# A change to a kernel

A Trainium2 kernel in raw Bass. Each change is traced through the code before it is run; then its result is given, and at the end why.

## The inputs

From the reference program:

~~~python
kernel_name = 'mk_conv_preact_d2_conv_nchw256_r2_8e9379'
~~~

The reference program's inputs, by name, type and shape:

~~~text
x: float32 [16, 128, 32, 32]
L0_conv_router_w: float32 [8, 256]
L0_conv_fused_w: float32 [1024, 16, 3, 3]
L0_conv_shared_w: float32 [128, 16, 1, 1]
L0_conv_gn_shared_g: float32 [128]
L0_conv_gn_shared_b: float32 [128]
L0_conv_expert_g: float32 [8, 128]
L0_conv_expert_b: float32 [8, 128]
L1_conv_qkv_w: float32 [384, 128]
L1_conv_qkv_b: float32 [384]
L1_conv_proj_w: float32 [128, 128]
L1_conv_proj_b: float32 [128]
L1_conv_cpb_w1: float32 [128, 2]
L1_conv_cpb_b1: float32 [128]
L1_conv_cpb_w2: float32 [8, 128]
L1_conv_dw_w: float32 [128, 1, 7, 7]
~~~

## The kernel

This version passes the check below. Parts that the changes do not touch are left out, as marked.

~~~python
from contextlib import ExitStack
import concourse.bass as bass
from concourse import mybir
F32 = mybir.dt.float32
F16 = mybir.dt.float16
BF16 = mybir.dt.bfloat16
I32 = mybir.dt.int32
U32 = mybir.dt.uint32
ALU = mybir.AluOpType
ACT = mybir.ActivationFunctionType
AX = mybir.AxisListType
B, C, H, W = 16, 128, 32, 32
PIX = H * W
HALF = PIX // 2
E = 8
TOP = 2
QD = 32
Q = C // QD
HEADS, HD = 8, 16
WS = 8
TOK = WS * WS
ROWS = H // WS
WROW = PIX // ROWS
PAIRS = (PIX // TOK) // 2
PAD = 3
HP = H + 2 * PAD
DWK = 7
TAP_RING = 3
HANK = 64
SLOT = B * HP
EPS = 1e-5
BN = float(1.0 / (1.0 + 1e-5) ** 0.5)
REL = 2 * WS - 1
GC = C // E
SH = 2 * 3 * GC
WPAD = W + 2
RUN = H * WPAD + W
WQ, WK, WV, WP, WSH = (C * n for n in range(5))
RWM = 5 * C
RWS = RWM + E
CW2 = RWS + E
EXG = CW2 + HEADS
EXB = EXG + E
VEC = EXB + E
SHG, SHB, BQ, BK, BV, BP = range(VEC, VEC + 6)
WCOLS = VEC + 6
AV4, AV16, OM = 0, C, 2 * C
PM = 2 * C + QD
CCOLS = PM + 2
ID, ID2, SEL, EYE, ONE, TBL = 0, C, 2 * C, 2 * C + 4 * C, 2 * C + 4 * C + B, 2 * C + 4 * C + B + C
TABLE = WS * REL * WS
TCOLS = TBL + TABLE
G_CONV, G_QKV, G_IMAGE = 6, 8, 16
SM_SETUP, SM_IMAGE = 4, PAIRS + 2
P_QK = 2
P_Y = 3
P_X = 5
SEMS = """
w_loaded x_loaded0 x_loaded1 x_loaded2 x_loaded3
setup_dve setup_act setup_pe setup_pool
xin_loaded xn_saved rows_loaded xn_done chosen chosen_w g_ready
y_copied bn_done aggr_done squares_done sums_done sm_ready setup_read group_read group_square group_var
rstd_done coef_scale coef_shift coefs_done silu_done sum_shared sum_first xr_done
xw_done xr_saved x1_loaded q_hi k_hi q_lo k_lo q_saved k_split k_split_hi k_saved stacked0 stacked1
v_done v_turned v_hi vt_done vt_saved vp_done s_ready s_max mx_done c_hi c_lo ct_done st_ready exp_done pv_done
recip_done o_done acc_done acc_saved
tap_zero tap_loaded0 tap_loaded1 tap_loaded2 tap_hi tap_lo tap_ready dw_ready dw_copied pe_turned acc_loaded out_done stored settled_sp settled_pool settled_dve
""".split()
def program(nc, x, wa, wx, dw, l1, cst, tmp, out):
    with ExitStack() as ctx:
        def sb(name, shape, dt=F32):
            return ctx.enter_context(nc.sbuf_tensor(name, shape, dt))
        def bank(name):
            return ctx.enter_context(nc.psum_tensor(name, [C, 512], F32))
        vt = sb("vt", [C, QD * SLOT])
        vt16 = vt[:, :].bitcast(F16).rearrange("p (i b c y) -> p i b c y", i=2, b=B, c=QD)
        pe_t = vt[:, :].rearrange("p (i b c y) -> p i b c y", i=2, b=B, c=QD)[:, :, :, :, 0:H // 2]
        vst = sb("vst", [C, 2, QD, HP], F16)
        xall = vt[:, 0:B * PIX].rearrange("p (b n) -> p b n", b=B)
        xsh = sb("xsh", [SH, TOP, H + 1, WPAD])
        y = sb("y", [C, 3, PIX])
        tc = y[:, :, :].rearrange("p k n -> p (k n)")
        xin = sb("xin", [C, PIX])
        xn = sb("xn", [C, H + 2, WPAD])
        xr = sb("xr", [C, PIX])
        x1 = sb("x1", [C, PIX])
        xw = sb("xw", [C, PIX])
        vn = sb("vn", [C, PIX])
        vtmp = sb("vtmp", [C, PIX])
        o = sb("o", [C, PIX])
        qhl = sb("qhl", [C, 2, PIX], F16)
        khl = sb("khl", [C, 2, PIX], F16)
        kpar = sb("kpar", [C, 2, 2 * PAIRS, 2, TOK], F16)
        stack = sb("stack", [C, 3 * Q * PIX // 2])
        qs = stack[:, 0:Q * PIX // 2].bitcast(F16).rearrange("p (i n) -> p i n", i=Q)
        ks = stack[:, Q * PIX // 2:].bitcast(F16).rearrange("p (i n) -> p i n", i=Q)
        TAPS = 2 * DWK * 2 * QD
        taps = stack[:, 0:TAP_RING * TAPS].rearrange("p (s n) -> p s n", s=TAP_RING)
        taps16 = stack[:, TAP_RING * TAPS:2 * TAP_RING * TAPS].bitcast(F16).rearrange("p (s t n) -> p s t n", s=TAP_RING, t=2)
        pt = sb("pt", [C, 2, 2, Q, TOK])
        vp = sb("vp", [C, 2 * PAIRS, Q, QD])
        wsel = sb("wsel", [SH, TOP, 2 * C])
        w = sb("w", [C, WCOLS])
        cc = sb("cc", [C, CCOLS])
        bias = sb("bias", [C, Q * C], F16)
        sel = sb("sel", [C, Q * C], BF16)
        ident2 = sb("ident2", [C, C], F16)
        identb = sb("identb", [C, C], BF16)
        rec = sb("rec", [C, WROW])
        gn0 = sb("gn0", [C, 2, B])
        route = sb("route", [C, B, 4])
        rnum = sb("rnum", [1, B * 4], I32)
        st = sb("st", [C, 6, 6])
        mv = sb("mv", [C, 3, 2])
        sq = sb("sq", [C, 3])
        gs = sb("gs", [C, 3, 2])
        var = sb("var", [C, 3])
        rstd = sb("rstd", [C, 3])
        power = sb("power", [C, 2, 2 * B])
        gb = sb("gb", [C, 2, 3])
        coef = sb("coef", [C, 2, 3])
        shift = sb("shift", [C, 3])
        coef2 = sb("coef2", [C, 2])
        mx = sb("mx", [C, HEADS])
        cm = sb("cm", [C, 2 * HEADS], BF16)
        ct = sb("ct", [C, C], BF16)
        btot = sb("btot", [C, 1])
        sst = sb("sst", [C, 2 * B, 6])
        smv = sb("smv", [C, B, 2])
        ssq = sb("ssq", [C, B])
        sva = sb("sva", [C, B])
        sgs = sb("sgs", [C, B, 2])
        srs = sb("srs", [C, 2 * B])
        rs = sb("rs", [B, 64])
        rb = sb("rb", [B, B, 4])
        ri = sb("ri", [B, 8], U32)
        l1s = sb("l1s", [3, C])
        hb = o[:, 0:TABLE]
        free = [y[:, n, :] for n in range(3)] + [xin[:, :], xr[:, :], x1[:, :], xw[:, :], o[:, :]]
        free += [t[:, :, :].rearrange("p t n -> p (t n)").bitcast(F32) for t in (qhl, khl)]
        free.append(pt[:, :, :, :, :].rearrange("p s w i n -> p (s w i n)"))
        free.append(xn[:, :, :].rearrange("p h w -> p (h w)")[:, 0:PIX])
        for t in (kpar[:, :, :, :, :].rearrange("p t w a m -> p (t w a m)").bitcast(F32),
                  vp[:, :, :, :].rearrange("p w i c -> p (w i c)")):
            free += [t[:, 0:PIX], t[:, PIX:2 * PIX]]
        acc = free[0:B]
        g = [bank("g0"), bank("g1")]
        sbk = [bank("s0"), bank("s1")]
        tbk = [bank("t0"), bank("t1")]
        pvb = bank("pv")
        sm = bank("sm")
        smb = sm[:, :].bitcast(BF16)
        xs = nc.dram_tensor("xs", [C, (H + 2) * WPAD], F32).ap()
        sq_d = nc.dram_tensor("sq_d", [2, C, PIX], F16).ap()
        sk_d = nc.dram_tensor("sk_d", [2, C, 2 * PIX], F16).ap()
        acc_d = nc.dram_tensor("acc_d", [B, C, PIX], F32).ap()
        sem = {n: ctx.enter_context(nc.semaphore(n)) for n in SEMS}
        tap_loaded = [sem[f"tap_loaded{n}"] for n in range(TAP_RING)]
        stacked = [sem["stacked0"], sem["stacked1"]]
        x_loaded = [sem[f"x_loaded{n}"] for n in range(4)]
        def use_base(b):
            last = isinstance(b, int) and b == B - 1
            return 2 * G_CONV + G_QKV + G_IMAGE * b - (G_CONV if last else 0)
        def conv_use(j):
            if isinstance(j, int) and j < 2:
                return (G_CONV + G_QKV) * j
            return use_base(j - 2)
        def qkv_use(j):
            if isinstance(j, int) and j == 0:
                return G_CONV
            last = isinstance(j, int) and j == B - 1
            return use_base(j - 1) + (0 if last else G_CONV)
        def proj_use(b):
            if isinstance(b, int) and b >= B - 2:
                return use_base(b) + (G_QKV if b == B - 2 else 0)
            return use_base(b) + G_CONV + G_QKV
        LAST_USE = proj_use(B - 1) + 2
        def small_slots(b):
            names = [f"max{p}" for p in range(PAIRS)]
            if not (isinstance(b, int) and b >= B - 2):
                names.insert(P_Y + 1, "gn_y")
                names.append("gn_x")
            return {n: k for k, n in enumerate(names)}
        def sm_use(b, name):
            before = SM_IMAGE * b - (2 if isinstance(b, int) and b == B - 1 else 0)
            return SM_SETUP + 5 + small_slots(b)[name] + before
        def images(eng, step):
            step(0, True, True, True)
            with eng.Fori(1, B - 3) as b:
                step(b, True, True, True)
            step(B - 3, True, True, False)
            step(B - 2, True, False, False)
            step(B - 1, False, False, False)
        block = ctx.enter_context(nc.Block())
        @block.sync
        def _(sp):
# ... lines 197 to 232 left out
            def image_acc(b):
                return acc_d[b] if isinstance(b, int) else acc_d[bass.ds(b, 1)].rearrange("b c n -> c (b n)")
            def save_xr(j):
                sp.wait_ge(sem["xr_done"], j + 1)
                sp.sem_inc(sem["settled_sp"], 1)
                sp.dma_start(image_acc(j), xr[:, :]).then_inc(sem["xr_saved"], 16)
            def load_x1(b):
                sp.wait_ge(sem["acc_saved"], 16 * b)
                sp.sem_inc(sem["settled_sp"], 1)
                sp.wait_ge(sem["xr_saved"], 16 * b + 16)
                sp.sem_inc(sem["settled_sp"], 1)
                sp.dma_start(x1[:, :], image_acc(b)).then_inc(sem["x1_loaded"], 16)
            def place_v(b):
                sp.wait_ge(sem["vt_done"], b + 1)
                sp.sem_inc(sem["settled_sp"], 1)
                images16 = vt[:, :].bitcast(F16).rearrange("p (i n) -> p i n", i=2)
                for part in range(2):
                    for i in range(2):
                        dst = images16[C // 2 * part:C // 2 * (part + 1), i, bass.ds(b * QD * HP, QD * HP)]
                        src = vst[C // 2 * i:C // 2 * (i + 1), part, :, :].rearrange("p c y -> p (c y)")
                        sp.dma_start(dst, src).then_inc(sem["vt_saved"], 16)
            def save_acc(b):
                sp.wait_ge(sem["acc_done"], 2 * b + 2)
                sp.sem_inc(sem["settled_sp"], 1)
                sp.dma_start(image_acc(b), x1[:, :]).then_inc(sem["acc_saved"], 16)
            def step(b, has1, has2, has3):
                place_v(b)
                load_x1(b)
                if has1:
                    save_qk(b + 1)
                    stack_qk(b + 1, 0)
                if has2:
                    save_xr(b + 2)
                if has1:
                    stack_qk(b + 1, 1)
                save_acc(b)
# ... lines 269 to 287 left out
        def _(pool):
# ... lines 289 to 315 left out
            def load_x(j):
                if not (isinstance(j, int) and j == 0):
                    pool.wait_ge(sem["sum_shared"], j)
                    pool.sem_inc(sem["settled_pool"], 1)
                src = x[j] if isinstance(j, int) else x[bass.ds(j, 1)]
                src = src.rearrange("c h w -> c (h w)") if isinstance(j, int) else src.rearrange("b c h w -> c (b h w)")
                pool.dma_start(xin[:, :], src).then_inc(sem["xin_loaded"], 16)
            def load_rows(j):
                pool.wait_ge(sem["xn_saved"], 16 * j + 16)
                pool.sem_inc(sem["settled_pool"], 1)
                for k in range(TOP):
                    e = pool.value_load(rnum[0:1, bass.ds(4 * j + 2 + k, 1)], min_val=0, max_val=E - 1)
                    size = (H + 2) * WPAD
                    for s in range(2):
                        src = bass.AP(xs.tensor, e * (GC * size) + s * WPAD, [[1, 3], [size, GC], [1, RUN]])
                        dst = xsh[SH // 2 * s:SH // 2 * (s + 1), k, :, :].rearrange("p h w -> p (h w)")[:, 0:RUN]
                        pool.dma_start(dst, src).then_inc(sem["rows_loaded"], 16)
            def rsqrt(j, n, count):
                pool.wait_ge(sem["group_var"], 2 * j + n + 1)
                nc.gpsimd.tensor_tensor(rstd[:, 0:count], var[:, 0:count], power[:, 0, 0:count],
                                        ALU.pow).then_inc(sem["rstd_done"], 1)
            def step(b, has1, has2, has3):
                pool.wait_ge(sem["v_turned"], b + 1)
                pool.sem_inc(sem["settled_pool"], 1)
# ... lines 340 to 345 left out
                nc.gpsimd.tensor_tensor(rows[:, 1], src, rows[:, 0], ALU.subtract).then_inc(sem["vt_done"], 1)
                if has2:
                    rsqrt(b + 2, 0, 3)
                if has3:
                    choose(b + 3)
                    load_x(b + 3)
                if has3:
                    load_rows(b + 3)
                if has2:
                    rsqrt(b + 2, 1, 1)
            load_x(0)
            choose(0)
            load_rows(0)
            rsqrt(0, 0, 3)
            choose(1)
            load_x(1)
            rsqrt(0, 1, 1)
            load_rows(1)
            rsqrt(1, 0, 3)
            choose(2)
            load_x(2)
            rsqrt(1, 1, 1)
            load_rows(2)
            images(pool, step)
            pool.wait_ge(sem["st_ready"], B * PAIRS)
            pool.memset(stack[:, 0:TAP_RING * TAPS], 0.0).then_inc(sem["tap_zero"], 1)
        @block.scalar
        def _(act):
            act.wait_ge(sem["setup_pe"], 1)
            act.activation(hb[:, 0:TABLE // 2], tbk[0][:, 0:TABLE // 2], ACT.Silu, scale=BN)
            act.activation(hb[:, TABLE // 2:], sbk[0][:, 0:TABLE // 2], ACT.Silu, scale=BN).then_inc(sem["setup_act"], 1)
            act.wait_ge(sem["setup_pe"], 2)
            act.activation(xw[:, 0:512], tbk[1][:, :], ACT.Sigmoid, scale=BN).then_inc(sem["setup_act"], 1)
            for n in range(2):
                act.wait_ge(sem["setup_dve"], (14, 19)[n])
                act.activation(rs[:, 8:16], rs[:, 0:8], ACT.Exp, bias=rs[:, 16:17],
                               accum_out=rs[:, 17:18]).then_inc(sem["setup_act"], 1)
            def normalise(j):
                act.wait_ge(sem["xin_loaded"], 16 * j + 16)
                if isinstance(j, int) and j == 0:
                    act.wait_ge(sem["setup_dve"], 9)
                    act.wait_ge(sem["setup_pool"], 1)
                    sc, sh = gn0[:, 0, 0:1], gn0[:, 1, 0:1]
                else:
                    act.wait_ge(sem["xn_saved"], 16 * j)
                    act.wait_ge(sem["g_ready"], conv_use(j - 1) + G_CONV)
                    sc, sh = gn0[:, 0, bass.ds(j, 1)], gn0[:, 1, bass.ds(j, 1)]
                act.activation(xn[:, 1:H + 1, 1:W + 1], xin[:, :].rearrange("p (y x) -> p y x", x=W), ACT.Identity, bias=sh, scale=sc).then_inc(sem["xn_done"], 1)
                act.wait_ge(sem["xn_done"], j + 1)
                if not (isinstance(j, int) and j == 0):
                    act.wait_ge(sem["rows_loaded"], 32 * TOP * j)
                act.dma_start(xs, xn[:, :, :].rearrange("p h w -> p (h w)")).then_inc(sem["xn_saved"], 16)
            def copy_y(j, k):
                u = conv_use(j)
                if k == 0:
                    if isinstance(j, int) and j == 0:
                        act.wait_ge(sem["setup_dve"], 33)
                    else:
                        act.wait_ge(sem["xr_done"], j)
                for h in range(2):
                    act.wait_ge(sem["g_ready"], u + 2 * k + h + 1)
                    act.activation(y[:, k, h * HALF:(h + 1) * HALF], g[h][:, :],
                                   ACT.Identity).then_inc(sem["y_copied"], 1)
            def silu(j, k):
                act.wait_ge(sem["coefs_done"], j + 1)
                act.activation(y[:, k, :], y[:, k, :], ACT.Silu, bias=coef[:, 1, k:k + 1],
                               scale=coef[:, 0, k:k + 1]).then_inc(sem["silu_done"], 1)
            def window(j):
                act.wait_ge(sem["coef_shift"], 2 * j + 2)
                if not (isinstance(j, int) and j == 0):
                    act.wait_ge(sem["g_ready"], qkv_use(j - 1) + G_QKV)
                else:
                    act.wait_ge(sem["setup_dve"], 33)
                src = xr[:, :].rearrange("p (wy r wx c) -> p wy r wx c", wy=ROWS, r=WS, wx=ROWS)
                dst = xw[:, :].rearrange("p (wy wx r c) -> p wy r wx c", wy=ROWS, r=WS, wx=ROWS)
                for wy in range(ROWS):
                    last = act.activation(dst[:, wy], src[:, wy], ACT.Identity, bias=coef2[:, 1:2],
                                          scale=coef2[:, 0:1])
                last.then_inc(sem["xw_done"], 1)
            def high_qk(b, n):
                dst, col, used, each, hi = ((qhl, BQ, "q_saved", 16, "q_hi"), (khl, BK, "k_split", 1, "k_hi"))[n]
                act.wait_ge(sem[used], each * b)
                for h in range(2):
                    act.wait_ge(sem["g_ready"], qkv_use(b) + 2 * n + h + 1)
                    act.activation(dst[:, 0, h * HALF:(h + 1) * HALF], g[h][:, :], ACT.Identity,
                                   bias=w[:, col:col + 1]).then_inc(sem[hi], 1)
            def part_k(b):
                act.wait_ge(sem["k_hi"], 2 * b + 2)
                act.wait_ge(sem["k_saved"], 16 * b)
                for par in range(2):
                    last = act.activation(kpar[:, 0, :, par, :], khl[:, 0, :].rearrange("p (w m) -> p w m", m=TOK),
                                          ACT.Identity, scale=cc[:, PM + par:PM + par + 1])
                last.then_inc(sem["k_split_hi"], 1)
            def v_out(b):
                u = qkv_use(b)
                act.wait_ge(sem["v_turned"], b)
                for h in range(2):
                    act.wait_ge(sem["g_ready"], u + 4 + h + 1)
                    act.activation(vn[:, h * HALF:(h + 1) * HALF], g[h][:, :], ACT.Identity,
                                   bias=w[:, BV:BV + 1]).then_inc(sem["v_done"], 1)
                act.wait_ge(sem["pv_done"], PAIRS * b)
                for h in range(2):
                    act.wait_ge(sem["g_ready"], u + 6 + h + 1)
                    for par in range(2):
                        rows = slice(TOK * par, TOK * par + TOK)
                        act.activation(vp[rows, PAIRS * h:PAIRS * (h + 1), :, HD * par:HD * par + HD],
                                       g[h][rows, :].rearrange("p (w i c) -> p w i c", w=PAIRS, i=Q),
                                       ACT.Identity).then_inc(sem["vp_done"], 1)
            def exponential(b, p):
                s = PAIRS * b + p
                act.wait_ge(sem["st_ready"], s + 1)
                act.wait_ge(sem["pv_done"], PAIRS * b + max(p - 1, 0))
                act.activation(pt[:, p % 2].rearrange("p w i n -> p (w i n)"), tbk[p % 2][:, :],
                               ACT.Exp).then_inc(sem["exp_done"], 1)
            def step(b, has1, has2, has3):
                if has2:
                    copy_y(b + 2, 0)
                for p in range(PAIRS):
                    if has2 and p == P_Y + 1:
                        for k in range(3):
                            silu(b + 2, k)
                    if has3 and p == PAIRS - 1:
                        normalise(b + 3)
                    exponential(b, p)
                    if has1 and p in (P_QK, P_QK + 1):
                        high_qk(b + 1, p - P_QK)
                    if has1 and p == P_QK + 1:
                        part_k(b + 1)
                    if has1 and p == 0:
                        window(b + 1)
                    if has2 and p < TOP:
                        copy_y(b + 2, p + 1)
                if has1:
                    v_out(b + 1)
            normalise(0)
            for k in range(3):
                copy_y(0, k)
            for k in range(3):
                silu(0, k)
            normalise(1)
            window(0)
            high_qk(0, 0)
            high_qk(0, 1)
            part_k(0)
            v_out(0)
            for k in range(3):
                copy_y(1, k)
            for k in range(3):
                silu(1, k)
            normalise(2)
            images(act, step)
            act.wait_ge(sem["acc_saved"], 16 * B)
            def pe_out(c):
                act.wait_ge(sem["dw_ready"], c + 1)
                act.activation(pe_t[:, :, :, c, :], (sbk + tbk)[c % 4][:, :].rearrange("p (b h y) -> p h b y", h=2, b=B),
                               ACT.Identity).then_inc(sem["dw_copied"], 1)
            for c in range(QD):
                if c % 2 == 0:
                    act.dma_start(acc[c // 2], acc_d[c // 2]).then_inc(sem["acc_loaded"], 16)
                act.wait_ge(tap_loaded[c % TAP_RING], 32 * (c // TAP_RING + 1))
                if c >= TAP_RING:
                    act.wait_ge(sem["dw_ready"], c - TAP_RING + 1)
                act.activation(taps16[0:C // 2, c % TAP_RING, 0, :], taps[0:C // 2, c % TAP_RING, :],
                               ACT.Identity).then_inc(sem["tap_hi"], 1)
                if c:
                    pe_out(c - 1)
            pe_out(QD - 1)
        @block.vector
        def _(dve):
            v = nc.vector
            step_no = [0]
            def link(ins):
                step_no[0] += 1
                ins.then_inc(sem["setup_dve"], 1)
                dve.wait_ge(sem["setup_dve"], step_no[0])
            dve.wait_ge(sem["w_loaded"], 64)
            link(v.tensor_copy(sel[:, :], tc[:, SEL:SEL + Q * C]))
            link(v.tensor_copy(ident2[:, :], tc[:, ID2:ID2 + C]))
            for b in range(B):
                dve.wait_ge(x_loaded[b // 4], 16)
                v.bn_stats(sst[:, 2 * b, :], xall[:, b, 0:HALF])
                last = v.bn_stats(sst[:, 2 * b + 1, :], xall[:, b, HALF:PIX])
            link(last)
            for b in range(B):
                last = v.bn_aggr(smv[:, b, :], sst[:, 2 * b:2 * b + 2, :].rearrange("p a s -> p (a s)"))
            link(last)
            link(v.tensor_tensor(ssq[:, :], smv[:, :, 0], smv[:, :, 0], ALU.mult))
            link(v.tensor_tensor(sgs[:, :, 1], smv[:, :, 1], ssq[:, :], ALU.add))
            v.tensor_scalar(ssq[:, :], smv[:, :, 1], PIX / (PIX - 1.0), None, ALU.mult)
            link(v.tensor_copy(sgs[:, :, 0], smv[:, :, 0]))
            dve.wait_ge(sem["sm_ready"], 1)
            v.tensor_copy(sgs[:, :, :].rearrange("p b t -> p (b t)"), sm[:, 0:2 * B]).then_inc(sem["setup_read"], 1)
            dve.wait_ge(sem["setup_read"], 1)
            v.tensor_tensor(sva[:, :], sgs[:, :, 0], sgs[:, :, 0], ALU.mult).then_inc(sem["group_square"], 1)
            dve.wait_ge(sem["group_square"], 1)
            link(v.scalar_tensor_tensor(out=sva[:, :], in0=sgs[:, :, 1], scalar=EPS, in1=sva[:, :],
                                        op0=ALU.add, op1=ALU.subtract))
            dve.wait_ge(sem["setup_pool"], 2)
            v.tensor_copy(gn0[:, 0, :], srs[:, 0:B])
            link(v.scalar_tensor_tensor(out=gn0[:, 1, :], in0=sgs[:, :, 0], scalar=-1.0, in1=srs[:, 0:B],
                                        op0=ALU.mult, op1=ALU.mult))
            link(v.tensor_tensor(sva[:, :], smv[:, :, 0], sgs[:, :, 0], ALU.subtract))
            v.tensor_tensor(smv[:, :, 0], sva[:, :], srs[:, 0:B], ALU.mult)
            link(v.tensor_tensor(smv[:, :, 1], srs[:, B:2 * B], srs[:, 0:B], ALU.mult))
            dve.wait_ge(sem["sm_ready"], 2)
            v.tensor_copy(rs[:, 0:8], sm[0:B, 0:E]).then_inc(sem["setup_read"], 1)
            dve.wait_ge(sem["setup_read"], 2)
            link(v.tensor_copy(rs[:, 40:48], rs[:, 0:8]))
            for n in range(2):
                if n:
                    link(v.tensor_scalar(rs[:, 0:8], rs[:, 24:32], 30.0, -30.0, ALU.min, ALU.max))
                link(v.tensor_reduce(rs[:, 18:19], rs[:, 0:8], AX.X, ALU.max))
                link(v.tensor_scalar(rs[:, 16:17], rs[:, 18:19], -1.0, None, ALU.mult))
                dve.wait_ge(sem["setup_act"], 3 + n)
                link(v.reciprocal(rs[:, 19:20], rs[:, 17:18]))
                link(v.tensor_scalar(rs[:, 24:32], rs[:, 8:16], rs[:, 19:20], None, ALU.mult))
            link(v.max(rs[:, 32:40], rs[:, 24:32]))
            link(v.max_index(ri[:, :], rs[:, 32:40], rs[:, 24:32]))
            link(v.tensor_tensor(rs[:, 20:21], rs[:, 32:33], rs[:, 33:34], ALU.add))
            link(v.tensor_scalar(rs[:, 21:22], rs[:, 20:21], 1e-6, None, ALU.add))
            link(v.reciprocal(rs[:, 22:23], rs[:, 21:22]))
            v.tensor_scalar(rs[:, 48:50], rs[:, 32:34], rs[:, 22:23], None, ALU.mult)
            link(v.tensor_copy(rs[:, 50:52], ri[:, 0:2]))
            for b in range(B):
                last = v.tensor_scalar(rb[:, b, :], rs[:, 48:52], tc[0:B, EYE + b:EYE + b + 1], None, ALU.mult)
            link(last)
            dve.wait_ge(sem["sm_ready"], 3)
            v.tensor_copy(route[:, :, :].rearrange("p b t -> p (b t)"), sm[:, 0:4 * B]).then_inc(sem["setup_read"], 1)
            dve.wait_ge(sem["setup_read"], 3)
            link(v.tensor_copy(identb[:, :], tc[:, ID:ID + C]))
            link(v.tensor_scalar(w[:, WQ:WQ + C], w[:, WQ:WQ + C], HD ** -0.5, None, ALU.mult))
            link(v.tensor_copy(rnum[:, :], route[0:1, :, :].rearrange("p b t -> p (b t)")))
            dve.wait_ge(sem["setup_act"], 2)
            src = xw[:, 0:512].rearrange("p (m h) -> p h m", h=HEADS)
            dst = bias[:, :].rearrange("p (h m) -> p h m", h=HEADS)
            link(v.tensor_scalar(dst, src, 16.0, None, ALU.mult))
            link(v.scalar_tensor_tensor(out=dst[TOK:C], in0=src[TOK:C], scalar=16.0, in1=dst[TOK:C],
                                        op0=ALU.mult, op1=ALU.subtract))
            dve.wait_ge(sem["sm_ready"], 4)
            v.tensor_tensor(btot[:, :], sm[:, 0:1], w[:, BP:BP + 1], ALU.add).then_inc(sem["setup_read"], 1)
            dve.wait_ge(sem["setup_read"], 4)
            link(v.tensor_scalar(w[:, BQ:BQ + 1], w[:, BQ:BQ + 1], HD ** -0.5, None, ALU.mult))
            def group_sums(j, n, count):
                v.tensor_tensor(sq[:, 0:count], mv[:, 0:count, 0], mv[:, 0:count, 0],
                                ALU.mult).then_inc(sem["squares_done"], 1)
                dve.wait_ge(sem["squares_done"], 2 * j + n + 1)
                v.tensor_tensor(mv[:, 0:count, 1], mv[:, 0:count, 1], sq[:, 0:count],
                                ALU.add).then_inc(sem["sums_done"], 1)
            def group_variance(j, n, count, use):
                dve.wait_ge(sem["sm_ready"], use)
                v.tensor_copy(gs[:, 0:count, :].rearrange("p k t -> p (k t)"),
                              sm[:, 0:2 * count]).then_inc(sem["group_read"], 1)
                dve.wait_ge(sem["group_read"], 2 * j + n + 1)
                v.tensor_tensor(sq[:, 0:count], gs[:, 0:count, 0], gs[:, 0:count, 0],
                                ALU.mult).then_inc(sem["group_square"], 1)
                dve.wait_ge(sem["group_square"], 2 * j + n + 2)
                v.scalar_tensor_tensor(out=var[:, 0:count], in0=gs[:, 0:count, 1], scalar=EPS,
                                       in1=sq[:, 0:count], op0=ALU.add,
                                       op1=ALU.subtract).then_inc(sem["group_var"], 1)
            def y_stats(j, k):
                for h in range(2):
                    dve.wait_ge(sem["y_copied"], 6 * j + 2 * k + h + 1)
                    last = v.bn_stats(st[:, 2 * k + h, :], y[:, k, h * HALF:(h + 1) * HALF])
                if k == 2:
                    last.then_inc(sem["bn_done"], 1)
                    dve.wait_ge(sem["bn_done"], 2 * j + 1)
                    dve.sem_inc(sem["settled_dve"], 1)
                    for k in range(3):
                        last = v.bn_aggr(mv[:, k, :], st[:, 2 * k:2 * k + 2, :].rearrange("p a s -> p (a s)"))
                    last.then_inc(sem["aggr_done"], 1)
                    dve.wait_ge(sem["aggr_done"], 2 * j + 1)
                    group_sums(j, 0, 3)
            def y_coefs(j):
                dve.wait_ge(sem["rstd_done"], 2 * j + 1)
                dve.wait_ge(sem["chosen"], j + 1)
                if not (isinstance(j, int) and j == 0):
                    dve.wait_ge(sem["silu_done"], 3 * j)
                v.tensor_tensor(coef[:, 0, :], rstd[:, :], gb[:, 0, :], ALU.mult).then_inc(sem["coef_scale"], 1)
                dve.wait_ge(sem["coef_scale"], 2 * j + 1)
                v.tensor_tensor(shift[:, :], gs[:, :, 0], coef[:, 0, :], ALU.mult).then_inc(sem["coef_shift"], 1)
                dve.wait_ge(sem["coef_shift"], 2 * j + 1)
                v.tensor_tensor(coef[:, 1, :], gb[:, 1, :], shift[:, :], ALU.subtract).then_inc(sem["coefs_done"], 1)
            def residual(j, part):
                wk = [(route[:, j, k:k + 1] if isinstance(j, int)
                       else route[:, :, :].rearrange("p b t -> p (b t)")[:, bass.ds(4 * j + k, 1)]) for k in range(TOP)]
                if part == 0:
                    dve.wait_ge(sem["silu_done"], 3 * j + 1)
                    if not (isinstance(j, int) and j == 0):
                        dve.wait_ge(sem["xr_saved"], 16 * j)
                        dve.wait_ge(sem["xw_done"], j)
                    v.tensor_tensor(xr[:, :], y[:, 0, :], xin[:, :], ALU.add).then_inc(sem["sum_shared"], 1)
                    return
                if part == 1:
                    dve.wait_ge(sem["silu_done"], 3 * j + 2)
                    dve.wait_ge(sem["sum_shared"], j + 1)
                    v.scalar_tensor_tensor(out=xr[:, :], in0=y[:, 1, :], scalar=wk[0], in1=xr[:, :],
                                           op0=ALU.mult, op1=ALU.add).then_inc(sem["sum_first"], 1)
                    return
                dve.wait_ge(sem["silu_done"], 3 * j + 3)
                dve.wait_ge(sem["sum_first"], j + 1)
                v.scalar_tensor_tensor(out=xr[:, :], in0=y[:, 2, :], scalar=wk[1], in1=xr[:, :],
                                       op0=ALU.mult, op1=ALU.add).then_inc(sem["xr_done"], 1)
                dve.wait_ge(sem["xr_done"], j + 1)
                for h in range(2):
                    last = v.bn_stats(st[:, h, :], xr[:, h * HALF:(h + 1) * HALF])
                last.then_inc(sem["bn_done"], 1)
                dve.wait_ge(sem["bn_done"], 2 * j + 2)
                dve.sem_inc(sem["settled_dve"], 1)
                v.bn_aggr(mv[:, 0, :], st[:, 0:2, :].rearrange("p a s -> p (a s)")).then_inc(sem["aggr_done"], 1)
                dve.wait_ge(sem["aggr_done"], 2 * j + 2)
                group_sums(j, 1, 1)
            def x_coefs(j):
                dve.wait_ge(sem["rstd_done"], 2 * j + 2)
                v.tensor_copy(coef2[:, 0:1], rstd[:, 0:1]).then_inc(sem["coef_scale"], 1)
                v.scalar_tensor_tensor(out=coef2[:, 1:2], in0=gs[:, 0, 0:1], scalar=-1.0, in1=rstd[:, 0:1],
                                       op0=ALU.mult, op1=ALU.mult).then_inc(sem["coef_shift"], 1)
            def maxima(b, p):
                s = PAIRS * b + p
                dve.wait_ge(sem["s_ready"], s + 1)
                v.tensor_reduce(mx[:, :], sbk[p % 2][:, :].rearrange("p (h m) -> p h m", h=HEADS), AX.X,
                                ALU.max).then_inc(sem["s_max"], 1)
                dve.wait_ge(sem["s_max"], s + 1)
                v.tensor_copy(cm[:, 0:HEADS], mx[:, :]).then_inc(sem["c_hi"], 1)
                dve.wait_ge(sem["c_hi"], s + 1)
                v.tensor_tensor(cm[:, HEADS:2 * HEADS], mx[:, :], cm[:, 0:HEADS], ALU.subtract).then_inc(sem["c_lo"], 1)
            def outputs(b, r):
                n = ROWS * b + r
                dve.wait_ge(sem["pv_done"], PAIRS * b + 2 * r + 2)
                v.reciprocal(rec[:, :], pvb[:, WROW:2 * WROW]).then_inc(sem["recip_done"], 1)
                dve.wait_ge(sem["recip_done"], n + 1)
                if r == 0 and not (isinstance(b, int) and b == 0):
                    dve.wait_ge(sem["acc_done"], 2 * b)
                v.tensor_tensor(o[:, r * WROW:(r + 1) * WROW].rearrange("p (r x c) -> p x r c", r=WS, x=ROWS),
                                pvb[:, 0:WROW].rearrange("p (x r c) -> p x r c", r=WS, x=ROWS),
                                rec[:, :].rearrange("p (x r c) -> p x r c", r=WS, x=ROWS),
                                ALU.mult).then_inc(sem["o_done"], 1)
            def low_qk(b, n):
                dst, col, hi, lo = ((qhl, BQ, "q_hi", "q_lo"), (khl, BK, "k_hi", "k_lo"))[n]
                for h in range(2):
                    part = slice(h * HALF, (h + 1) * HALF)
                    dve.wait_ge(sem[hi], 2 * b + h + 1)
                    v.scalar_tensor_tensor(out=dst[:, 1, part], in0=g[h][:, :], scalar=w[:, col:col + 1],
                                           in1=dst[:, 0, part], op0=ALU.add, op1=ALU.subtract
                                           ).then_inc(sem[lo], 1)
            def part_k(b):
                dve.wait_ge(sem["k_lo"], 2 * b + 2)
                dve.wait_ge(sem["k_saved"], 16 * b)
                for par in range(2):
                    last = v.tensor_scalar(kpar[:, 1, :, par, :], khl[:, 1, :].rearrange("p (w m) -> p w m", m=TOK),
                                           cc[:, PM + par:PM + par + 1], None, ALU.mult)
                last.then_inc(sem["k_split"], 1)
            def turn_v(b):
                dve.wait_ge(sem["v_done"], 2 * b + 2)
                dve.wait_ge(sem["vt_done"], b)
                v.transpose(vtmp[:, :].rearrange("p (c y) -> p y c", c=QD),
                            vn[:, :].rearrange("p (y x) -> p y x", x=W)[:, :, ::-1]).then_inc(sem["v_turned"], 1)
            def step(b, has1, has2, has3):
                for p in range(PAIRS):
                    s = PAIRS * b + p
                    dve.wait_ge(sem["sm_ready"], sm_use(b, f"max{p}"))
                    dve.wait_ge(sem["st_ready"], s)
                    v.tensor_copy(ct[0:2 * HEADS, :], smb[0:2 * HEADS, 0:C]).then_inc(sem["ct_done"], 1)
                    if p < PAIRS - 1:
                        maxima(b, p + 1)
                    if p % 2 == 0 and p:
                        outputs(b, p // 2 - 1)
                    if has2 and p == P_Y:
                        group_variance(b + 2, 0, 3, sm_use(b, "gn_y"))
                    if has1 and p in (P_QK, P_QK + 1):
                        low_qk(b + 1, p - P_QK)
                    if has2 and p == P_Y:
                        y_coefs(b + 2)
                    if has2 and p <= TOP:
                        y_stats(b + 2, p)
                    if has1 and p == P_QK + 2:
                        part_k(b + 1)
                    if has2 and p >= P_X:
                        residual(b + 2, p - P_X)
                if has1:
                    maxima(b + 1, 0)
                outputs(b, ROWS - 1)
                if has2:
                    group_variance(b + 2, 1, 1, sm_use(b, "gn_x"))
                u = proj_use(b)
                for h in range(2):
                    dve.wait_ge(sem["g_ready"], u + h + 1)
                    dve.wait_ge(sem["x1_loaded"], 16 * b + 16)
                    part = slice(h * HALF, (h + 1) * HALF)
                    v.scalar_tensor_tensor(out=x1[:, part], in0=g[h][:, :], scalar=btot[:, 0:1], in1=x1[:, part],
                                           op0=ALU.add, op1=ALU.add).then_inc(sem["acc_done"], 1)
                if has1:
                    turn_v(b + 1)
                if has2:
                    x_coefs(b + 2)
            for k in range(3):
                y_stats(0, k)
            group_variance(0, 0, 3, SM_SETUP + 1)
            y_coefs(0)
            residual(0, 0)
            residual(0, 1)
            residual(0, 2)
            group_variance(0, 1, 1, SM_SETUP + 2)
            x_coefs(0)
            low_qk(0, 0)
            low_qk(0, 1)
            part_k(0)
            turn_v(0)
            for k in range(3):
                y_stats(1, k)
            group_variance(1, 0, 3, SM_SETUP + 3)
            y_coefs(1)
            residual(1, 0)
            residual(1, 1)
            residual(1, 2)
            group_variance(1, 1, 1, SM_SETUP + 4)
            x_coefs(1)
            maxima(0, 0)
            images(dve, step)
            for c in range(QD):
                r = c % TAP_RING
                dve.wait_ge(sem["tap_hi"], c + 1)
                v.tensor_tensor(taps16[0:C // 2, r, 1, :], taps[0:C // 2, r, :], taps16[0:C // 2, r, 0, :],
                                ALU.subtract).then_inc(sem["tap_lo"], 1)
                dve.wait_ge(sem["tap_lo"], c + 1)
                v.tensor_copy(taps16[C // 2:C, r, :, :].rearrange("p t n -> p (t n)"),
                              taps16[0:C // 2, r, :, :].rearrange("p t n -> p (t n)")).then_inc(sem["tap_ready"], 1)
            def turn_back(b):
                dve.wait_ge(sem["dw_copied"], QD)
                if b >= 2:
                    dve.wait_ge(sem["g_ready"], LAST_USE + 2 * (b - 1))
                dst = (vn, vtmp)[b % 2][:, :].rearrange("p (i y x) -> p i y x", i=2, x=W)
                for half in range(2):
                    last = v.transpose(dst[:, half], pe_t[:, half, b].rearrange("p c y -> p y c"))
                last.then_inc(sem["pe_turned"], 1)
            turn_back(0)
            dve.wait_ge(sem["acc_loaded"], 16 * B)
            for b in range(B):
                if b + 1 < B:
                    turn_back(b + 1)
                for h in range(2):
                    dve.wait_ge(sem["g_ready"], LAST_USE + 2 * b + h + 1)
                    part = slice(h * HALF, (h + 1) * HALF)
                    v.tensor_tensor(acc[b][:, part], g[h][:, :], acc[b][:, part], ALU.add).then_inc(sem["out_done"], 1)
        @block.tensor
        def _(pe):
            mm = nc.tensor.matmul
            pe.wait_ge(sem["w_loaded"], 64)
            for n, bk in enumerate((tbk[0], sbk[0])):
                at = TBL + n * TABLE // 2
                last = mm(bk[:, 0:TABLE // 2], l1s[:, :], tc[0:3, at:at + TABLE // 2], start=True, stop=True)
            last.then_inc(sem["setup_pe"], 1)
            pe.wait_ge(sem["setup_act"], 1)
            for m in range(TOK):
                at = (WS - 1 - m % WS) * REL * WS + (WS - 1 - m // WS) * WS
                for part in range(2):
                    last = mm(tbk[1][TOK * part:TOK * part + TOK, HEADS * m:HEADS * m + HEADS],
                              hb[:, at:at + TOK], w[:, CW2:CW2 + HEADS], start=True, stop=True)
            last.then_inc(sem["setup_pe"], 1)
            pe.wait_ge(sem["setup_dve"], 7)
            mm(sm[:, 0:2 * B], cc[:, AV4:AV4 + C], sgs[:, :, :].rearrange("p b t -> p (b t)"), start=True,
               stop=True).then_inc(sem["sm_ready"], 1)
            pe.wait_ge(sem["setup_dve"], 11)
            mm(sm[0:B, 0:E], smv[:, :, 0], w[:, RWM:RWM + E], start=True, stop=False)
            mm(sm[0:B, 0:E], smv[:, :, 1], w[:, RWS:RWS + E], start=False, stop=True).then_inc(sem["sm_ready"], 1)
            pe.wait_ge(sem["setup_dve"], 28)
            mm(sm[:, 0:4 * B], tc[0:B, ONE:ONE + C], rb[:, :, :].rearrange("p b t -> p (b t)"), start=True,
               stop=True).then_inc(sem["sm_ready"], 1)
            pe.wait_ge(sem["setup_read"], 3)
            mm(sm[:, 0:1], w[:, WP:WP + C], w[:, BV:BV + 1], start=True, stop=True).then_inc(sem["sm_ready"], 1)
            pe.wait_ge(sem["setup_dve"], 34)
            def convolve(j, k):
                first = isinstance(j, int) and j == 0
                if k == 0:
                    pe.wait_ge(sem["xn_done"], j + 1)
                    for h in range(2):
                        if isinstance(j, int) and j == 1:
                            pe.wait_ge(sem["vp_done"], 2 * h + 2)
                        elif isinstance(j, int) and j == 2:
                            pe.wait_ge(sem["y_copied"], G_CONV + 2 * TOP + h + 1)
                        elif not first:
                            pe.wait_ge(sem["acc_done"], 2 * (j - 3) + h + 1)
                        mm(g[h][:, :], w[:, WSH:WSH + C], xn[:, 1 + 16 * h:17 + 16 * h, 1:W + 1], start=True,
                           stop=True).then_inc(sem["g_ready"], 1)
                    return
                if k == 1:
                    pe.wait_ge(sem["rows_loaded"], 32 * TOP * (j + 1))
                    pe.wait_ge(sem["chosen_w"], 16 * TOP * (j + 1))
                for h in range(2):
                    pe.wait_ge(sem["y_copied"], 6 * j + 2 * (k - 1) + h + 1)
                    for dy in range(2):
                        last = mm(g[h][:, :], wsel[:, k - 1, C * dy:C * dy + C],
                                  xsh[:, k - 1, dy + 16 * h:dy + 16 * h + 16, 0:W], start=(dy == 0), stop=(dy == 1))
                    last.then_inc(sem["g_ready"], 1)
            def average(j, n, count, col, maxima=0):
                pe.wait_ge(sem["sums_done"], 2 * j + n + 1)
                if n or not (isinstance(j, int) and j == 0):
                    pe.wait_ge(sem["group_read"], 2 * j + n)
                pe.wait_ge(sem["ct_done"], maxima)
                mm(sm[:, 0:2 * count], cc[:, col:col + C], mv[:, 0:count, :].rearrange("p k t -> p (k t)"),
                   start=True, stop=True).then_inc(sem["sm_ready"], 1)
# ... lines 846 to 859 left out
            def project_v(b):
                nat = xw[:, :].rearrange("p (wy wx r c) -> p wy r wx c", wy=ROWS, r=WS, wx=ROWS)
                for h in range(2):
                    pe.wait_ge(sem["k_lo"], 2 * b + h + 1)
                    for k in range(2):
                        last = mm(g[h][:, k * WROW:(k + 1) * WROW], w[:, WV:WV + C], nat[:, 2 * h + k],
                                  start=True, stop=True)
                    last.then_inc(sem["g_ready"], 1)
            def project_vt(b):
                wv = w[:, WV:WV + C].rearrange("p (i t c) -> p t i c", i=Q, t=2)
                for h in range(2):
                    pe.wait_ge(sem["v_done"], 2 * b + h + 1)
                    for n in range(PAIRS):
                        win = PAIRS * h + n
                        for par in range(2):
                            last = mm(g[h][TOK * par:TOK * par + TOK, n * TOK:n * TOK + TOK],
                                      xw[:, win * TOK:win * TOK + TOK], wv[:, par], start=True, stop=True)
                    last.then_inc(sem["g_ready"], 1)
# ... lines 878 to 909 left out
            def values(b, p):
# ... lines 911 to 924 left out
                last.then_inc(sem["pv_done"], 1)
            def turn_maxima(b, p, has2):
                pe.wait_ge(sem["c_lo"], PAIRS * b + p + 1)
                pe.wait_ge(sem["ct_done"], PAIRS * b + p)
                pe.wait_ge(sem["group_read"], min(2 * b + 4, 2 * B) if isinstance(b, int) and not has2
                           else 2 * b + 4 + (p > P_Y))
                nc.tensor.transpose(smb[0:2 * HEADS, 0:C], cm[:, :], identb[:, :]).then_inc(sem["sm_ready"], 1)
            def step(b, has1, has2, has3):
                if has2:
                    convolve(b + 2, 0)
                for p in range(PAIRS):
                    if p + 1 < PAIRS:
                        scores(b, p + 1)
                    turn_maxima(b, p, has2)
                    if p:
                        values(b, p - 1)
                    turned_scores(b, p)
                    if has2 and p == P_Y:
                        average(b + 2, 0, 3, AV16, PAIRS * b + p + 1)
                    if has2 and p < TOP:
                        convolve(b + 2, p + 1)
                    if has1 and p in (P_QK, P_QK + 1):
# ... lines 947 to 950 left out
                values(b, PAIRS - 1)
                if has2:
                    average(b + 2, 1, 1, AV4, PAIRS * (b + 1))
                if has1:
# ... lines 955 to 1045 left out
def kernel(**inputs):
# ... lines 1047 to 1052 left out
    args = {k: nc.dram_tensor(k, v.shape, mybir.dt.from_np(v.dtype), kind="ExternalInput").ap()
            for k, v in arrays.items()}
    out = nc.dram_tensor("out", (B, C, H, W), F32, kind="ExternalOutput").ap()
# ... lines 1056 to 1059 left out
~~~

## The check

Each version is built for the chip and then run in the instruction-level simulator with its race detector on. The run must end, and the outputs must be finite and agree with the reference within bounds. A version can fail by a data race, a semaphore race, a deadlock, NaN or inf, wrong values, a read of memory that it has not written, or a refusal by the build. The simulator fills memory that was never written with NaN and refuses most reads of bytes that still belong to an earlier tile. The race detector takes semaphore waits and drains, with what follows from them, as order. Queue order serves between TensorE's matmuls and transposes, except in the row-tile case below; on another engine it does not order a compute instruction's write after an earlier compute instruction's read, whatever the distance. It also counts as data races, when nothing orders them, two engines on one PSUM bank and 32-partition quadrant, reads included; two matmuls from different row tiles of one tiling mode into one bank and quadrant; and two Pool instructions in which different Q7 cores both read or both write the same 16 partitions, the cores being counted from each operand's start partition. A wait on an engine's compute instruction covers its earlier compute instructions. Most reads of SBUF or PSUM bytes last written under another tensor's name are refused, padding included.

## Change 1, to the kernel above

~~~diff
--- before.py
+++ after.py
@@ -54,7 +54,7 @@
 SM_SETUP, SM_IMAGE = 4, PAIRS + 2
 P_QK = 2
 P_Y = 3
-P_X = 5
+P_X = 4
 SEMS = """
 w_loaded x_loaded0 x_loaded1 x_loaded2 x_loaded3
 setup_dve setup_act setup_pe setup_pool
@@ -464,7 +464,7 @@
                     if has2 and p == P_Y + 1:
                         for k in range(3):
                             silu(b + 2, k)
-                    if has3 and p == PAIRS - 1:
+                    if has3 and p == PAIRS - 2:
                         normalise(b + 3)
                     exponential(b, p)
                     if has1 and p in (P_QK, P_QK + 1):
@@ -719,7 +719,7 @@
                         y_stats(b + 2, p)
                     if has1 and p == P_QK + 2:
                         part_k(b + 1)
-                    if has2 and p >= P_X:
+                    if has2 and p in range(P_X, P_X + 3):
                         residual(b + 2, p - P_X)
                 if has1:
                     maxima(b + 1, 0)
~~~

### Trace

1. The hunks in order:
   - `P_X = 5` becomes `P_X = 4`. It touches vector `step`, which calls `residual(b + 2, p - P_X)` on `xr`, `y`, `xin`, `route`, `st`, `mv`, `sq` and increments sum_shared, sum_first, xr_done, bn_done, aggr_done, squares_done, sums_done.
   - `normalise(b + 3)` moves from p = 7 to p = 6 on ScalarE. It touches `xn`, `xin`, `xs`, xn_done, xn_saved.
   - The guard becomes `p in range(P_X, P_X + 3)`.

2. Does each part still run once? PAIRS = 1024/64/2 = 8. Before, p = 5, 6, 7 gave parts 0, 1, 2. Now p = 4, 5, 6 give the same parts. At p = 7 the old guard would have called part 3, which falls into the last branch a second time; `range(4, 7)` excludes it. xr_done, bn_done and aggr_done keep their counts.

3. Is part 0 at p = 4 fed in time? It waits `silu_done` 3j+1 with j = b+2. ScalarE issues the three `silu` calls at p = 4 (`P_Y + 1`), ahead of `exponential(b, 4)`. They wait `coefs_done` j+1, which VectorE raises in `y_coefs` at p = 3. For b = 0, silu needs coefs_done 3 and part 0 needs silu_done 7; neither needs a later VectorE instruction.

4. May `xr` be overwritten one pair sooner? Its readers, besides the in-place sums of `residual(b+1, 1)` and `residual(b+1, 2)`, which the sum_first and xr_done waits cover, are `save_xr(b+1)`, `window(b+1)` and the earlier `bn_stats`. Part 0 waits `xr_saved` 16j and `xw_done` j. SP issued that save in step b-1 (for b = 0, in its prologue), and ScalarE runs that window at p = 0. The old `bn_stats` is covered by its bn_done wait. For b = 0 the values are 32 and 2, both reachable. `load_x1(b)` waits xr_saved 16b+16; `save_xr(b+1)` could only follow `residual(b+1, 0)`, which waited for exactly that count, so no later DMA fills it.

5. The statistics in part 2 now come at p = 6:
   - `st` was last read by `bn_aggr` at p = 2, followed by an aggr_done wait.
   - `mv` was read by TensorE in `average(b + 2, 0, ...)`; `group_variance` at p = 3 waits its sm_ready.
   - `sq` was read by the op that raises group_var. Pool's `rsqrt` waits for that, and `y_coefs` waits rstd_done, so the write-after-read has a semaphore path.
   
   The second average still stands after all pairs and waits sums_done 2j+2. Hence the `sm` slots in `small_slots` are unchanged.

6. Can ScalarE block at p = 6? `normalise(b+3)` waits xin_loaded 16(b+3)+16. Pool's `load_x(b+3)` waits `sum_shared` b+3, raised by part 0. With the old P_X that was p = 5; now it is p = 4. VectorE at p = 4 needs max4, `scores(b, 5)`, and pv_done 8b+4 for `outputs(b, 1)`; values(b, 3) needs only exponentials through 3. ScalarE has already issued exponentials through 5. The hidden waits of `choose` stand between, as does part of `scores`; these lines are left out. Both remain in the same queue order as before.

7. The other waits of `normalise`: xn_saved 16j names its previous DMA, `g_ready` names the finish of conv b+2 (TensorE pairs 0 and 1), and rows_loaded 64j names rows of b+2, loaded in the previous step. For j = 3 these are 48, conv_use(2)+6, and 192. No one needs exponential 6 or 7.

8. Do the earlier loads harm readers? `xin` was read by normalise(b+2) and part 0; sum_shared follows both, the first through xn_done, convolution and silu. `xsh` is rewritten after xn_saved, and ScalarE's DMA followed the g_ready wait for all six conv groups. `xs` is rewritten after rows_loaded. TensorE's next read of `xn` waits xn_done b+4.

9. What of `y`, released sooner? `copy_y(b+3, 0)` comes only in the next step and waits xr_done. `coef2` is written at step end, after part 0 waited xw_done for its reader. The `pt` slots keep their pv_done waits.

10. Ends: at b = 13 `has3` is false, so no normalise; residual(15) runs at 4, 5, 6. At b = 14, `has2` is false. The prologue is untouched. Operands and shapes are unchanged.

11. Weighing: the riskiest access is the `xr` write at p = 4, closed by `dve.wait_ge(sem["xw_done"], j)` and the xr_saved wait. The riskiest wait is xin_loaded at p = 6, fed by sum_shared from p = 4. Printed lines show no cycle and no lost order, so the forecast is a pass, with residual doubt on the hidden `choose`.

Verdict before the run: it passes the check (chance of passing: 90 in 100).

### Result

The version passed the check.

## Why change 1 passed

A near version failed with a data race:

~~~text
RaceCondition: Single-core race (core 0)
WRITE(xr) without proper synchronization with prior op READ(xr) that updates xr_saved to 48, but this WRITE only waited on xr_saved >= 32. The prior op is SDMA packets on HWDGE queue of SP (qSPDynamicHW) engines 0,1,2,3,4,5,6,7,8,9,10,11,12,13,14,15 (#37 on engine 0).
Prior Instruction I-125 :  SP DMACopy out=[dt.float32@acc_d_set+262144:[[1024, 128], [1, 1024]]] in=[dt.float32@xr_set:[[1024, 128], [1, 1024]]] queue=qSPDynamicHW mode=Copy oob_is_err=True cce_op=AluOpType.bypass single_packet=False ant_dge_precooked=True  update:S[xr_saved]+=16
[cut]
~~~

From that version to this one:

~~~diff
--- before.py
+++ after.py
@@ -720,5 +720,5 @@
                     if has1 and p == P_QK + 2:
                         part_k(b + 1)
-                    if has2 and p >= P_X:
+                    if has2 and p in range(P_X, P_X + 3):
                         residual(b + 2, p - P_X)
                 if has1:
~~~

The change holds because `residual` still runs exactly three times per image. PAIRS is 8, so `p in range(P_X, P_X + 3)` with `P_X = 4` admits p = 4, 5 and 6. The rule comes from the code: `residual` returns early only for parts 0 and 1, and any other part runs the final branch, which writes `xr` and raises `xr_done`.

The near version had `if has2 and p >= P_X:`, which also admits p = 7 as part 3. In step 0 that repeats the final branch for image 2. Its first run had already raised `xr_done` to 3, which releases SP's `sp.dma_start(image_acc(j), xr[:, :])` for j = 2. The message fits: offset 262144 is 2 × 128 × 1024, image 2 of `acc_d`, and that save takes `xr_saved` to 48. VectorE had waited only for 32, in part 0, so the extra write to `xr` is unordered with the DMA's read. The message does not print the writing instruction, but part 3 is the only write of `xr` that can follow that save's release with a wait for no more than 32: parts 0 to 2 of image 2 precede the release, and `residual(3, 0)` waits for 48.

At the earlier place, part 0 still waits `xr_saved` 16j and `xw_done` j. ScalarE's earlier `normalise` needs `xin_loaded`, and `load_x` needs the `sum_shared` now raised at p = 4; ScalarE reaches that `normalise` with exponentials through 5 already issued.

On a chip. No chip run of this version is shown, and a pass in the simulator leaves that open.

The trace in hindsight. The forecast was right. Step 2 decided it: it counted 4, 5, 6 and saw that the old guard would run part 3 through the last branch. Step 4 supplied the waits that protect the three wanted parts.

Step 7 is false in its example: "loaded in the previous step" does not hold for j = 3, where the awaited rows come from `load_rows(2)` in Pool's prologue; the count 192 is right.

Step 6 rested partly on left-out lines of `choose` and `scores`. The pass settles, for the simulator, the doubt about a deadlock there, and it agrees with step 5's account of `st`, `mv` and `sq`.

To carry over. When a constant that starts a run of staged calls inside a fixed loop is lowered, count the calls under an open-ended guard: one extra trip may fall into the last branch and rewrite a buffer whose DMA has already been released.
